# A change to a kernel

A Trainium2 kernel in raw Bass. Each change is traced through the code before it is run; then its result is given, and at the end why.

## The inputs

From the reference program:

~~~python
kernel_name = 'mk_conv_attn_hybrid_d4_conv_nhwc768_r4_7e69f8'
~~~

The reference program's inputs, by name, type and shape:

~~~text
x: float32 [8, 16, 16, 192]
L0_conv_qkv_w: float32 [192, 576]
L0_conv_qkv_b: float32 [576]
L0_conv_proj_w: float32 [192, 192]
L0_conv_proj_b: float32 [192]
L0_conv_rel_pos_h: float32 [27, 16]
L0_conv_rel_pos_w: float32 [27, 16]
L0_conv_norm1_w: float32 [192]
L0_conv_norm1_b: float32 [192]
L0_conv_norm2_w: float32 [192]
L0_conv_norm2_b: float32 [192]
L0_conv_fc1_w: float32 [192, 768]
L0_conv_fc1_b: float32 [768]
L0_conv_fc2_w: float32 [768, 192]
L0_conv_fc2_b: float32 [192]
L1_conv_w_qkv: float32 [192, 576]
L1_conv_b_qkv: float32 [576]
L1_conv_w_proj: float32 [192, 192]
L1_conv_b_proj: float32 [192]
L1_conv_rel_pos_h: float32 [63, 16]
L1_conv_rel_pos_w: float32 [63, 16]
L2_attn_W_kqv: float32 [192, 576]
L2_attn_b_kqv: float32 [576]
L2_attn_W_proj: float32 [192, 192]
L2_attn_b_proj: float32 [192]
L2_ffn_router_w: float32 [8, 192]
L2_ffn_w1: float32 [8, 512, 192]
L2_ffn_w2: float32 [8, 192, 512]
L3_attn_w_qkv: float32 [192, 576]
L3_attn_w_out: float32 [192, 192]
L3_attn_b_out: float32 [192]
L3_ffn_w_router: float32 [4, 192]
L3_ffn_gamma1: float32 [192]
L3_ffn_beta1: float32 [192]
L3_ffn_w1: float32 [1344, 192]
L3_ffn_b1: float32 [1344]
L3_ffn_w2: float32 [384, 960]
L3_ffn_b2: float32 [384]
~~~

## The kernel

This version passes the check below. Parts that the changes do not touch are left out, as marked.

~~~python
from contextlib import ExitStack
from itertools import chain
import numpy as np
import concourse.bass as bass
from concourse import mybir
F32 = mybir.dt.float32
BF16 = mybir.dt.bfloat16
ALU = mybir.AluOpType
ACT = mybir.ActivationFunctionType
AX = mybir.AxisListType
B, HH, WW, D = 8, 16, 16, 192
NTOK = HH * WW
HEADS, HD = 12, 16
QUADS, QH = 3, 4
IMGS = 2
TURNS = B // IMGS
T = IMGS * NTOK
TT = T // 128
CH = 96
WS = 14
NPAD = WS * WS
RR = 16
INNER = WS * WS
EDGE = NTOK - INNER
HALF0 = INNER // 2
EB = 2 * WS
MLP = 4 * D
NM = MLP // 128
# ... lines 29 to 35 left out
RING = 2
TURN_LAG, PV_LAG = 2, 3
P_RING = 3
VW = 2 * HD
WL = 2 * QUADS * 128 + D
class Attn:
    def __init__(self, name, scale, rel=0, pad=False, causal=False, act_keeps=False, pairs=False):
        self.name, self.scale, self.rel, self.pad, self.causal = name, scale, rel, pad, causal
        self.pairs = pairs
# ... lines 45 to 52 stand in the diff
PAIRS = 6
VALUE_LAG = 3
PAIR_STEPS = 10
class Signals:
    def __init__(self, nc, ctx, loop, names, per):
        self.sem = {n: ctx.enter_context(nc.semaphore(f"{loop}_{n}")) for n in names}
        self.per = {n: per.get(n, 1) for n in names}
        self.made = dict.fromkeys(names, 0)
class Port:
    def __init__(self, signals):
        self.s = signals
        self.seen = dict.fromkeys(signals.sem, 0)
        self.base = dict(self.seen)
        self.stage(0, 0)
        self.starting = True
    def stage(self, turn, coming=None, rounds=0, looping=False):
        self.turn, self.coming, self.rounds, self.looping = turn, coming, rounds, looping
        self.starting = False
        self.seen["dve_step"] = 0
    def next(self, name, n=1):
        self.seen[name] += n
        return self.s.sem[name], self.rounds * self.s.per[name] + self.seen[name]
    def passed(self, name, n):
        self.seen[name] += n
    def mark(self):
        self.base = dict(self.seen)
    def behind(self, name, n):
        return self.base[name] + n > self.seen[name]
    def to(self, name, n):
        return self.next(name, self.base[name] + n - self.seen[name])
    def ended(self, names, n):
        for name in names:
            self.seen[name] = self.base[name] + n
# ... lines 86 to 91 stand in the diff
NAMES = ["dve_step", "var_ready", "rstd_ready", "rows_ready", "turned", "xt0_ready", "xt1_ready", "q01_mm", "q2k0_mm",
         "k12_mm", "v_mm", "q01_ready", "q2k0_ready", "k12_ready", "v_ready", "rel_mm", "rel0_ready",
# ... lines 94 to 100 stand in the diff
        attend(i)
        while at < hops and at * steps < (i + 1) * hops:
            next(side, None)
            at += 1
    for _ in side:
        pass
# ... lines 107 to 111 left out
def round_a(q, run, jobs, more):
    a0, a1, a2, a3 = jobs
    run(q, L0, 1, a1(q, 0), 12)
    run(q, L1, 0, a1(q, 1), 12)
    run(q, L1, 1, a2(q, 0), 7)
    run(q, L2, 0, a2(q, 1), 7)
# ... lines 118 to 146 left out
    for hs, ws, at in parts:
# ... lines 148 to 155 left out
def program(nc, a, out, per):
    with ExitStack() as ctx:
        def sb(name, *shape, dt=F32):
            return ctx.enter_context(nc.sbuf_tensor(name, list(shape), dt))
        def sem(name):
            return ctx.enter_context(nc.semaphore(name))
        xall = sb("xall", 128, TURNS * TT, D)
        x = sb("x", 128, TT, D + 1)
        xn = sb("xn", 128, TT, D + 1)
        ou = sb("ou", 128, QUADS, NTOK)
        att = sb("att", 128, 2, D + 1)
        xt = sb("xt", CH + 1, 2, T)
        xp = sb("xp", CH + 1, 2, NTOK)
        qn = sb("qn", 128, QUADS, NTOK)
        qt = sb("qt", 128, IMGS, QUADS, NTOK)
        kz = sb("kz", 128, IMGS, 2, QUADS, NTOK)
        relt = sb("relt", 128, IMGS, QUADS, NTOK)
        ke = sb("ke", 128, IMGS, 2, QUADS, EDGE)
        negmax = sb("negmax", 128, P_RING, 2)
        v = sb("v", 128, IMGS, 3, HEADS, VW)
        ring = sb("ring", 128, 4 * 1024)
        p = ring[:, 0:P_RING * 512].rearrange("p (i k) -> p i k", i=P_RING)
# ... lines 178 to 183 stand in the diff
        mv = sb("mv", 128, TT, 2)
        ve = sb("ve", 128, 4)
        rstd = sb("rstd", 128, 4)
        nhalf = sb("nhalf", 128, 4)
        gsc = sb("gsc", CH + 1, 2)
# ... lines 189 to 204 left out
        gate = sb("gate", 128, IMGS, 2, E3)
        ones = sb("ones", 128, 128)
        order = sb("order", 128, E2)
        tri16 = sb("tri16", 128, 128, dt=BF16)
        ident16 = sb("ident16", 128, 128, dt=BF16)
        zone = sb("zone", 128, 4248)
        hid = zone[:, 0:NM * NTOK].rearrange("p (m t) -> p m t", m=NM)
        hids = [hid, relt[:, :, :, :].rearrange("p i s t -> p (i s) t")]
        z0 = NM * NTOK
        kpadz = zone[:, z0:z0 + 6 * NPAD].rearrange("p (c s k) -> p c s k", c=2, s=QUADS)
        hid2 = zone[:, 0:8 * T].rearrange("p (m t) -> p m t", m=8)
        lx = zone[:, z0:z0 + 772].rearrange("p (i d) -> p i d", i=TT)
        xg = zone[:, z0 + 772:z0 + 1544].rearrange("p (i d) -> p i d", i=TT)
# ... lines 218 to 224 stand in the diff
        moe2 = lw[:, 0:E2 * 4 * D].rearrange("p (e k n) -> p e k n", e=E2, k=4)
        rw = sb("rw", 128, 2 * E2 * I2)
# ... lines 227 to 237 stand in the diff
        ffn2a = rw[0:CH + 1, n3:n3 + 4 * D].rearrange("p (c f n) -> p c f n", c=2, f=2)
        cols = sb("cols", CH + 1, 2, 4)
        gb3 = sb("gb3", 128, 2, D)
        ident = sb("ident", 128, 128)
        par = sb("par", 128, 2, 2)
        vpad = sb("vpad", 98, HEADS, VW)
        winrow = sb("winrow", 128, EDGE)
# ... lines 245 to 247 left out
        rout = sb("rout", CH, 2, E2 + E3)
        ps = ctx.enter_context(nc.psum_tensor("ps", [128, 8, 512], F32))
        ld_x, ld_x_rest, ld_qkv, ld_rel, ld_rest, ld_b, ld_moe, ld_late, ld_ffn = (
            sem(n) for n in ("ld_x", "ld_x_rest", "ld_qkv", "ld_rel", "ld_rest", "ld_b", "ld_moe", "ld_late",
                          "ld_ffn"))
        set_up, const_ready, set_b, ffn2_summed = sem("set_up"), sem("const_ready"), sem("set_b"), sem("ffn2_summed")
        imp_in, imp_mm, imp_step, imp_done, stored = (sem("imp_in"), sem("imp_mm"), sem("imp_step"),
                                                      sem("imp_done"), sem("stored"))
        sa = Signals(nc, ctx, "a", NAMES, per.get("a", {}))
# ... lines 257 to 270 stand in the diff
        def turn_x(t):
            return xall[:, bass.ds(t * TT, TT), :]
        def image_x(t, im):
            return xall[:, bass.ds(t * TT + im * 2, 2), :]
        block = ctx.enter_context(nc.Block())
        @block.sync
        def _(sp):
            tokens = a["x"].rearrange("(t p) d -> p t d", p=128)
            sp.dma_start(xall[:, 0:TT, :], tokens[:, 0:TT, :]).then_inc(ld_x, 16)
            for dst, src in loads_qkv:
                sp.dma_start(dst, src).then_inc(ld_qkv, 16)
            for dst, src in loads_rel:
                sp.dma_start(dst, src).then_inc(ld_rel, 16)
# ... lines 284 to 296 stand in the diff
            with sp.Fori(0, TURNS) as t:
                sp.wait_ge(sbb.sem["turn_end"], (t + 1) * IMGS)
                sp.dma_start(out.rearrange("(t p) d -> p t d", p=128)[:, bass.ds(t * TT, TT), :],
                             turn_x(t)).then_inc(stored, 16)
            sp.wait_ge(stored, 16 * TURNS)
        @block.tensor
        def _(pe):
            def mm(o, w, m, start=True, stop=True):
                return pe.matmul(o, w, m, start=start, stop=stop)
            def turn_over(q, tiles):
                for c in range(2):
                    n = CH + c
                    at = 0
                    for z in tiles:
                        m = z.shape[0]
                        last = pe.transpose(ps[0:n, 6 + c, at:at + m], z[:, c * CH:c * CH + n], ident[0:m, 0:m])
                        at += m
# ... lines 314 to 319 left out
            def qkv(q, l, im):
# ... lines 321 to 357 left out
                if l.rel:
# ... lines 359 to 361 left out
                    for half in range(2):
# ... lines 363 to 365 left out
                        for k in range(8):
                            at = 8 * half + k
                            pe.matmul(oh_[:, :, k, :], rwt[:, 0, at % l.rel, :], qi[:, :, at, :],
                                      start=k == 0, stop=True, skip_group_check=True)
                        for k in range(8):
                            at = 8 * half + k
# ... lines 372 to 375 left out
            def attention(q, l, im):
# ... lines 377 to 381 left out
                def scores(i):
                    head, edge = l.tiles[i]
                    r, s, c = where(head)
                    if i >= RING:
                        if q.behind("exp_done", i - RING + 1):
                            pe.wait_ge(*q.to("exp_done", i - RING + 1))
                    bank = ps[:, i % RING, :]
# ... lines 389 to 396 left out
                    elif l.pad:
                        for half in range(2):
                            o = bank[0:HALF0, half * INNER:(half + 1) * INNER]
                            hs = slice(HALF0 * half, HALF0 * half + HALF0)
# ... lines 401 to 407 left out
                    else:
                        for half in range(2):
                            o = bank[:, half * NTOK:(half + 1) * NTOK]
                            hs = slice(128 * half, 128 * half + 128)
# ... lines 412 to 431 left out
                def turn_p(i):
                    if q.behind("exp_done", i + 1):
                        pe.wait_ge(*q.to("exp_done", i + 1))
                    if i >= 2:
                        if q.behind("pt_done", i - 1):
                            pe.wait_ge(*q.to("pt_done", i - 1))
# ... lines 438 to 443 left out
                def values(i):
                    head, edge = l.tiles[i]
                    if q.behind("pt_done", i + 1):
                        pe.wait_ge(*q.to("pt_done", i + 1))
# ... lines 448 to 450 left out
                    bank, t0 = (2, s * NTOK) if s < 2 else (5, 0)
                    todo = products(i)
                    for n_, (vv, c0, k, tok) in enumerate(todo):
                        last = mm(ps[32 * j:32 * j + 32, bank, t0 + tok:t0 + tok + k], vv,
                                  pt[0:vv.shape[0], i % PV_LAG, c0:c0 + k], n_ == 0, n_ == len(todo) - 1)
                    last.then_inc(*q.adds("pv_mm"))
                def step(i):
                    if i == 0:
                        if l.pad:
                            pe.wait_ge(const_ready, 1)
                            pe.wait_ge(*q.next("rel0_ready"))
                            pe.wait_ge(*q.next("rel1_ready"))
                            pe.wait_ge(*q.next("edge_ready"))
                        elif l.rel:
                            pe.wait_ge(*q.next("rel0_ready"))
                            pe.wait_ge(*q.next("rel1_ready"))
                        q.mark()
                    if i < n:
                        scores(i)
                    if TURN_LAG <= i < n + TURN_LAG:
                        turn_p(i - TURN_LAG)
                    if PV_LAG <= i:
                        values(i - PV_LAG)
                    if i == n + PV_LAG - 1:
# ... lines 475 to 481 stand in the diff
                            pe.wait_ge(*q.to("max_done", i))
                    if back is not None:
                        s2 = back // 2
                        if q.behind("shift_done", s2 + 1):
# ... lines 486 to 507 stand in the diff
                        pe.wait_ge(*q.to("max_done", 2 * s + 2))
                    for half in range(2):
                        last = pe.transpose(ps[:, 5, half * 128:half * 128 + 128], neg[:, s % 2, half, :], ident[:, :])
                    last.then_inc(*q.adds("neg_mm"))
                def values(s):
                    if q.behind("exp_done", 2 * s + 2):
# ... lines 514 to 525 stand in the diff
                    if front is not None or back is not None:
                        scores(front, back)
                    if i in (2, 4, 6):
                        shift(i // 2 - 1)
                    if i in (5, 7, 9):
                        values((i - 5) // 2)
                    if i == PAIR_STEPS - 1:
                        q.ended(("max_done", "exp_done"), PAIRS)
                        q.ended(("shift_done",), QUADS)
                return step
            def run(q, l, im, side, hops):
                if l.pairs:
                    slot(PAIR_STEPS, paired(q, l, im), side, hops)
                else:
                    slot(len(l.tiles) + PV_LAG, attention(q, l, im), side, hops)
# ... lines 541 to 551 left out
            def project(q, l, im):
                yield from turn_back(q)
                wait_xt(q)
                for i in range(2):
                    t0 = im * NTOK + i * 128
# ... lines 557 to 573 left out
            def gate_logits(q, w, im):
                n = w.shape[2]
                wait_xt(q)
                for i in range(2):
                    t0 = im * NTOK + i * 128
# ... lines 579 to 588 left out
            def side_a1(q, im):
# ... lines 590 to 605 left out
                mm(ps[0:CH, 6, NTOK:NTOK + 2], ggrp[:, :], gst[:, 0, :]).then_inc(*q.adds("stat_mm"))
                yield
                pe.wait_ge(*q.next("stat_ready"))
                mm(ps[0:CH, 6, NTOK + 2:NTOK + 4], ggrp[:, :], gst[:, 1, :]).then_inc(*q.adds("stat_mm"))
# ... lines 610 to 630 left out
            def side_b1(q, im):
# ... lines 632 to 638 left out
                for e in range(E3):
                    for half in range(2):
                        at = (e % 2) * NTOK + half * 128
# ... lines 642 to 663 left out
            def side_b2(q, im):
# ... lines 665 to 669 left out
                for i in range(2):
# ... lines 671 to 673 left out
                    for c in range(2):
                        t0 = im * NTOK + i * 128
# ... lines 676 to 690 left out
            mm(ps[:, 0, 0:E2], ones[:, :], imp[:, :]).then_inc(imp_mm, 1)
# ... lines 692 to 740 left out
            pe.wait_ge(ld_b, 16 * len(loads_b))
# ... lines 742 to 746 left out
            with pe.Fori(0, TURNS - 1) as t:
                q.stage(t, t + 1, t, True)
                round_b(q, run, jobs, True)
            q.stage(TURNS - 1, rounds=TURNS - 2)
            round_b(q, run, jobs, False)
        @block.scalar
        def _(act):
            def xt0(q, im, w=None):
                act.wait_ge(*q.next("turned", 1))
                q.passed("turned", 1)
                dst, src = xt[0:CH, 0, im * NTOK:(im + 1) * NTOK], ps[0:CH, 6, 0:NTOK]
                sc = {} if w is None else {"scale": cols[0:CH, 0, w:w + 1], "bias": cols[0:CH, 0, w + 1:w + 2]}
                f = ACT.Copy if w is None else ACT.Identity
                ins = act.activation(dst, src, f, **sc)
                if w == 0:
                    for z, pk in by_window(src, xp[0:CH, 0, :]):
                        ins = act.activation(pk, z, f, **sc)
                ins.then_inc(*q.adds("xt0_ready"))
# ... lines 765 to 771 stand in the diff
                act.wait_ge(*q.next("k12_mm"))
                if l.pairs:
                    ins = act.activation(kz[:, im, 0, 1:3, :].rearrange("p s t -> p (s t)"), ps[:, 6, :], ACT.Identity,
                                         scale=l.scale, bias=one16[:, 0:1])
                else:
                    for c in range(2):
                        ins = act.activation(kz[:, im, c, 1:3, :].rearrange("p s t -> p (s t)"), ps[:, 6, :],
# ... lines 779 to 781 left out
                if l.pad:
                    yield
                if l.rel:
                    for half in range(2):
                        act.wait_ge(*q.next("rel_mm"))
                        src = ps[0:64, 6 + half, 0:QUADS * 128].rearrange("p (s t) -> p s t", s=QUADS)
                        dst = relt[0:64, im, :, half * 128:(half + 1) * 128]
                        if l.pad:
                            n = 8 - 2 * half
                            src = src.rearrange("p s (h w) -> p s h w", h=8)[:, :, 0:n, 0:WS]
                            dst = relt[0:64, im, :, 8 * half * WS:(8 * half + n) * WS]
                            dst = dst.rearrange("p s (h w) -> p s h w", h=n)
                        ins = act.activation(dst, src, ACT.Copy)
                    ins.then_inc(*q.adds("rel0_ready"))
                    yield
            def attention(q, l):
                n = len(l.tiles)
                def keep_turned(i):
                    if q.behind("pt_mm", i + 1):
                        act.wait_ge(*q.to("pt_mm", i + 1))
                    if i >= PV_LAG:
                        if q.behind("pv_mm", i - PV_LAG + 1):
                            act.wait_ge(*q.to("pv_mm", i - PV_LAG + 1))
                    bank = ps[:, 3 + i % 2, :]
# ... lines 806 to 811 left out
                    ins.then_inc(*q.adds("pt_done"))
                def step(i):
# ... lines 814 to 817 left out
                    if i < n:
                        if q.behind("max_done", i + 1):
                            act.wait_ge(*q.to("max_done", i + 1))
# ... lines 821 to 823 left out
                        bank = ps[:, i % RING, :]
                        if l.tiles[i][1]:
                            parts = [(EDGE, 0, NTOK, 0)]
                        elif l.pad:
                            parts = [(HALF0, 0, INNER, 0), (HALF0, INNER, INNER, 1)]
                        elif l.causal:
# ... lines 830 to 832 left out
                        for m, at, k, c in parts:
                            ins = act.activation(p[0:m, i % P_RING, at:at + k], bank[0:m, at:at + k], ACT.Exp,
                                                 bias=negmax[0:m, i % P_RING, c:c + 1])
                        ins.then_inc(*q.adds("exp_done"))
                    if i == n + PV_LAG - 1:
                        act.wait_ge(*q.to("pv_mm", n))
                        quads01 = ps[:, 2, :].rearrange("p (s t) -> p s t", s=2)
                        quad2 = ps[:, 5, 0:NTOK].rearrange("p (s t) -> p s t", s=1)
                        for dst, src in ((ou[:, 0:2, :], quads01), (ou[:, 2:3, :], quad2)):
                            for z, pk in by_window(dst, src) if l.pad else [(dst, src)]:
                                ins = act.activation(z, pk, ACT.Copy)
# ... lines 844 to 850 stand in the diff
                    back = i - VALUE_LAG
                    if 0 <= back < PAIRS:
                        if q.behind("st_mm", back + 1):
                            act.wait_ge(*q.to("st_mm", back + 1))
# ... lines 855 to 863 stand in the diff
                        act.activation(ou[:, 2, :], ps[:, 5, NTOK:T], ACT.Copy).then_inc(*q.adds("at_ready"))
                        q.ended(("st_mm",), PAIRS)
                        q.ended(("pv_mm",), QUADS)
# ... lines 867 to 873 stand in the diff
                for m in range(0, NM, 2):
                    act.wait_ge(*q.next("fc1_mm"))
                    act.activation(z[:, m:m + 2, :].rearrange("p m t -> p (m t)"), ps[:, 6 + m // 2 % 2, :],
                                   func).then_inc(*q.adds("h_ready"))
                yield
            def gate_exp(q, im):
                act.wait_ge(*q.next("gate_in"))
                act.activation(ge[:, 2 * im:2 * im + 2, :], gl[:, 2 * im:2 * im + 2, :], ACT.Exp)\
# ... lines 882 to 1033 left out
        def _(dve):
# ... lines 1035 to 1057 left out
            def xt1(q, im, w=None):
                dve.wait_ge(*q.next("turned", 2))
                dst, src = xt[:, 1, im * NTOK:(im + 1) * NTOK], ps[0:CH + 1, 7, 0:NTOK]
# ... lines 1061 to 1069 left out
            def divide(q):
                dve.wait_ge(*q.next("back_mm"))
                z = ps[:, 6:8, 0:QUADS * 128].rearrange("p i (h d) -> p i h d", h=HEADS)
                dve.reciprocal(rsum[:, :, :], z[:, :, :, HD]).then_inc(*q.adds("dve_step"))
# ... lines 1074 to 1077 left out
            def qkv(q, l, im):
# ... lines 1079 to 1102 left out
                if l.rel:
# ... lines 1104 to 1109 left out
                    c0, c1 = (ps[64:128, b, 0:QUADS * 128].rearrange("p (s h w) -> p s h w", s=QUADS, h=HH)
                              for b in (6, 7))
                    if not l.pad:
                        dst = relt[64:128, im, :, :].rearrange("p s (h w) -> p s h w", h=HH)
# ... lines 1114 to 1117 left out
                    else:
# ... lines 1119 to 1122 left out
                        def edge(r, z, hs, ws, below):
                            at, n, w = (INNER + EB, 2, WW) if below else (INNER, WS, 2)
                            dst = relt[r, im, :, at:at + n * w].rearrange("p s (h w) -> p s h w", h=n)[:, :, hs, ws]
# ... lines 1126 to 1132 left out
                        dve.wait_ge(*q.next("rel0_ready"))
                        r0, r1 = (ps[lo, b, 0:QUADS * 128].rearrange("p (s h w) -> p s h w", s=QUADS, h=8)
# ... lines 1135 to 1138 left out
                    ins.then_inc(*q.adds("rel1_ready"))
                    yield
            def attention(q, l):
                n = len(l.tiles)
                def row_max(i):
                    if q.behind("sc_mm", i + 1):
                        dve.wait_ge(*q.to("sc_mm", i + 1))
                    bank = ps[:, i % RING, :]
# ... lines 1147 to 1156 left out
                    ins.then_inc(*q.adds("max_done"))
                def keep_turned(i):
                    if q.behind("pt_mm", i + 1):
                        dve.wait_ge(*q.to("pt_mm", i + 1))
                    if i >= PV_LAG:
                        if q.behind("pv_mm", i - PV_LAG + 1):
                            dve.wait_ge(*q.to("pv_mm", i - PV_LAG + 1))
                    bank = ps[:, 3 + i % 2, :]
                    if l.tiles[i][1]:
                        dve.tensor_copy(pt[0:EDGE, i % PV_LAG, 0:EDGE], bank[0:EDGE, 0:EDGE])
                        ins = dve.tensor_copy(pt[0:98, i % PV_LAG, EDGE:3 * EDGE], bank[0:98, EDGE:3 * EDGE])
                    else:
                        m, k = (HALF0, 4 * HALF0) if l.pad else (128, NTOK + 128 if l.causal else T)
                        ins = dve.tensor_copy(pt[0:m, i % PV_LAG, 0:k], bank[0:m, 0:k])
                    ins.then_inc(*q.adds("pt_done"))
                def step(i):
                    if i == 0:
                        q.mark()
                    if i < n:
                        row_max(i)
                    if TURN_LAG <= i < n + TURN_LAG and not l.act_keeps:
                        keep_turned(i - TURN_LAG)
# ... lines 1179 to 1196 stand in the diff
                        q.mark()
                    if i < PAIRS:
                        row_max(i)
                    if i in (2, 4, 6):
                        shift(i // 2 - 1)
                    if i == PAIR_STEPS - 1:
                        q.ended(("sc_mm",), PAIRS)
                        q.ended(("neg_mm",), QUADS)
# ... lines 1205 to 1211 stand in the diff
                dve.wait_ge(*q.next(name))
                dst = x[:, 2 * im:2 * im + 2, 0:D]
                return dve.tensor_tensor(dst, ps[:, 6, 0:2 * D].rearrange("p (i d) -> p i d", i=2), dst, ALU.add)
            def probabilities(q, n, im):
                i2 = slice(2 * im, 2 * im + 2)
                dve.wait_ge(*q.next("gate_mm"))
                lg = ps[:, 6, 0:2 * n].rearrange("p (i e) -> p i e", i=2)
                dve.tensor_reduce(gm[:, i2], lg, AX.X, ALU.max).then_inc(*q.adds("dve_step"))
                dve.wait_ge(*q.own("dve_step"))
                dve.tensor_tensor(gl[:, i2, 0:n], lg, gm[:, i2].unsqueeze(2).to_broadcast([128, 2, n]),
                                  ALU.subtract).then_inc(*q.adds("gate_in"))
                dve.wait_ge(*q.next("gate_exp"))
                dve.tensor_reduce(gs[:, i2], ge[:, i2, 0:n], AX.X, ALU.add).then_inc(*q.adds("dve_step"))
# ... lines 1225 to 1227 left out
                return gs[:, i2].unsqueeze(2).to_broadcast([128, 2, n])
# ... lines 1229 to 1237 left out
            def side_a1(q, im):
# ... lines 1239 to 1268 left out
                dve.tensor_tensor(gst[:, 1, :], gbi[0:CH, :], mv[0:CH, 0:2, 1], ALU.add).then_inc(*q.adds("stat_ready"))
                yield
                dve.wait_ge(*q.next("stat_mm"))
                dve.tensor_scalar(ve[0:CH, 0:2], gvar, 1e-5, None, ALU.add).then_inc(*q.adds("var_ready"))
# ... lines 1273 to 1278 left out
                dve.tensor_scalar(xt[:, 1, im * NTOK:(im + 1) * NTOK], ps[0:CH + 1, 7, 0:NTOK],
                                  gsc[:, 1:2], gbi[:, 1:2], ALU.mult, ALU.add).then_inc(*q.adds("xt1_ready"))
# ... lines 1281 to 1320 left out
            def side_b1(q, im):
# ... lines 1322 to 1356 left out
                dve.tensor_tensor(yb[:, i2, :], yb[:, i2, :], g3[:, 1], ALU.add).then_inc(*q.adds("dve_step"))
# ... lines 1358 to 1382 left out
            def side_b2(q, im):
                i2 = slice(2 * im, 2 * im + 2)
# ... lines 1385 to 1387 left out
                dve.tensor_tensor(x[:, i2, 0:D], x[:, i2, 0:D], lx[:, i2, 0:D], ALU.add).then_inc(*q.adds("dve_step"))
# ... lines 1389 to 1391 left out
                for e, (c0, c1) in enumerate(SEGS):
                    ins = dve.tensor_tensor(yb[:, i2, c0:c1],
                                            ps[:, 6, 0:2 * D].rearrange("p (i d) -> p i d", i=2)[:, :, c0:c1],
                                            gate[:, im, :, e:e + 1].to_broadcast([128, 2, c1 - c0]), ALU.mult)
                ins.then_inc(*q.adds("dve_step"))
                dve.wait_ge(*q.own("dve_step"))
                dve.tensor_tensor(image_x(q.turn, im), x[:, i2, 0:D], yb[:, i2, :], ALU.add)\
# ... lines 1399 to 1404 stand in the diff
            dve.memset(ones16[:, :], 1.0)
            for e in range(E2):
                dve.memset(order[:, e:e + 1], float(E2 - e))
            for z in (x, xn, att):
# ... lines 1409 to 1414 left out
            dve.memset(v[:, :, :, :, HD:VW], 1.0).then_inc(set_up, 1)
# ... lines 1416 to 1418 left out
            q = Port(sa)
# ... lines 1420 to 1422 left out
            with dve.Fori(0, TURNS - 1) as t:
                q.stage(t, t + 1, t, True)
                dve.sem_clear(q.s.sem["dve_step"])
                round_a(q, run, jobs, True)
            q.stage(TURNS - 1, rounds=TURNS - 2)
            dve.sem_clear(q.s.sem["dve_step"])
            round_a(q, run, jobs, False)
            dve.wait_ge(sa.sem["turn_end"], TURNS * IMGS)
# ... lines 1431 to 1436 left out
            dve.tensor_scalar(imp[:, :], rrun[:, :], 1.0, 0.01, ALU.add, ALU.add).then_inc(imp_step, 1)
# ... lines 1438 to 1444 left out
            def gates(q):
# ... lines 1446 to 1449 left out
                for k in range(2):
                    dve.tensor_reduce(gm[:, :], cw[:, :, :], AX.X, ALU.max).then_inc(*q.adds("dve_step"))
# ... lines 1452 to 1457 left out
                    dve.tensor_reduce(gm[:, :], oh[:, k], AX.X, ALU.max).then_inc(*q.adds("dve_step"))
# ... lines 1459 to 1466 left out
                dve.tensor_tensor(oh[:, 2], oh[:, 0], oh[:, 1], ALU.add).then_inc(*q.adds("dve_step"))
# ... lines 1468 to 1474 left out
                dve.tensor_reduce(gs[:, :], cw[:, :, :], AX.X, ALU.add).then_inc(*q.adds("dve_step"))
# ... lines 1476 to 1482 left out
            def experts(q, more):
# ... lines 1484 to 1486 left out
                for e in range(E2):
                    dve.wait_ge(*q.next("fc2_mm"))
                    for i in range(TT):
                        dst = x[:, i, 0:D]
# ... lines 1491 to 1502 left out
            q = Port(sm)
# ... lines 1504 to 1506 left out
            q.passed("acc_done", 2)
            q.passed("fc2_mm", 2)
            over(q)
            with dve.Fori(0, TURNS - 1) as t:
                q.stage(t, t + 1, t, True)
                dve.sem_clear(q.s.sem["dve_step"])
                experts(q, True)
            q.stage(TURNS - 1, rounds=TURNS - 2)
            dve.sem_clear(q.s.sem["dve_step"])
# ... lines 1516 to 1522 stand in the diff
            dve.wait_ge(ld_b, 16 * len(loads_b))
            q = Port(sbb)
            start_b(q, run, jobs)
            dve.wait_ge(ld_ffn, 16 * len(loads_ffn))
            dve.tensor_tensor(ffn2[:, :, 0, :], ffn2[:, :, 0, :], ffn2[:, :, 1, :], ALU.add)
            dve.tensor_tensor(ffn2a[:, :, 0, :], ffn2a[:, :, 0, :], ffn2a[:, :, 1, :], ALU.add)\
                .then_inc(ffn2_summed, 1)
            with dve.Fori(0, TURNS - 1) as t:
                q.stage(t, t + 1, t, True)
                dve.sem_clear(q.s.sem["dve_step"])
                round_b(q, run, jobs, True)
            q.stage(TURNS - 1, rounds=TURNS - 2)
            dve.sem_clear(q.s.sem["dve_step"])
            round_b(q, run, jobs, False)
        return {"a": sa.made, "m": sm.made, "b": sbb.made}
def attention_weights(w, b):
    o = np.zeros((CH + 1, 2, WL), np.float32)
# ... lines 1540 to 1558 left out
        for axis, table in enumerate((rh, rw)):
            o[j, 0:HD, axis, :, j, 0:n] = table[idx].transpose(2, 0, 1)
    return o.reshape(128, -1)
def constants():
# ... lines 1563 to 1565 left out
    e1, e0 = np.zeros((2, 2, RR, NTOK), np.float32)
    e1[0, h, t] = e1[1, w, t] = 1
    e0[0, h % WS, t] = e0[1, w % WS, t] = 1
    edge = np.concatenate([t.reshape(HH, WW)[0:WS, WS:].ravel(), t[WS * WW:]])
    a, b = np.divmod(np.arange(NPAD), WS)
    ee = np.zeros((2, RR, EDGE + NPAD), np.float32)
    ee[:, :, 0:EDGE] = e0[:, :, edge]
    ee[0, a, EDGE + np.arange(NPAD)] = ee[1, b, EDGE + np.arange(NPAD)] = 1
    winrow = np.zeros((2, QH, RR, EDGE), np.float32)
    for n in range(4):
        row = n // 2, WS + n % 2
        real_h, real_w = (WS if n // 2 == 0 else HH - WS), (WS if n % 2 == 0 else WW - WS)
        ee[row][0:EDGE] = window[edge] != n
        ee[row][EDGE:] = (a < real_h) & (b < real_w)
        winrow[n // 2, :, WS + n % 2] = np.where(window[edge] == n, MASKED, 0)
    i = np.arange(128)
    c = np.arange(CH) // 6
    even = (i // 32 % 2 == 0).astype(np.float32)
    one16 = (i % 32 == HD).astype(np.float32).reshape(128, 1)
    par = np.stack([even, 1 - even], 1)
    par = np.stack([par * np.float32(L0.scale), par * np.float32(L3.scale)], 1).astype(np.float32)
# ... lines 1587 to 1593 stand in the diff
def by_head(z):
    o = np.zeros((2, QH, RR, QH, z.shape[2]), np.float32)
    for j in range(QH):
        o[:, j, :, j] = z
    return o.reshape(128, -1)
def kernel(**inputs):
    import concourse.bacc as bacc
    from concourse.bass_utils import run_bass_kernel_spmd as run
    i = {n: np.asarray(z) for n, z in inputs.items()}
    a = constants()
    a["x"] = i["x"].reshape(B * NTOK, D)
    l0 = attention_weights(i["L0_conv_qkv_w"], i["L0_conv_qkv_b"])
    l1 = attention_weights(i["L1_conv_w_qkv"], i["L1_conv_b_qkv"])
    perm = np.r_[D:2 * D, 0:D, 2 * D:3 * D]
    l2 = attention_weights(i["L2_attn_W_kqv"][:, perm], i["L2_attn_b_kqv"][perm])
    l3 = attention_weights(i["L3_attn_w_qkv"], None)
    a["wp"] = np.stack([by_chunk(i[w], i[b]) for w, b in (("L0_conv_proj_w", "L0_conv_proj_b"),
# ... lines 1611 to 1643 left out
    per = {}
    for _ in range(2):
        nc = bacc.Bacc("TRN2", target_bir_lowering=False, num_devices=1)
        aps = {n: nc.dram_tensor("in_" + n, z.shape, F32, kind="ExternalInput").ap() for n, z in a.items()}
        out = nc.dram_tensor("out", (B * NTOK, D), F32, kind="ExternalOutput").ap()
        per = program(nc, aps, out, per)
    r = run(nc, [{"in_" + n: z for n, z in a.items()}], core_ids=[0])
    return r.results[0]["out"].reshape(B, HH, WW, D)
~~~

## The check

Each version is built for the chip and then run in the instruction-level simulator with its race detector on. The run must end, and the outputs must be finite and agree with the reference within bounds. A version can fail by a data race, a semaphore race, a deadlock, NaN or inf, wrong values, a read of memory that it has not written, or a refusal by the build. The simulator fills memory that was never written with NaN and refuses most reads of bytes that still belong to an earlier tile.

## Change 1, to the kernel above

~~~diff
--- before.py
+++ after.py
@@ -45,8 +45,8 @@
         self.tiles = [(h, e) for h in range(HEADS) for e in range(2)] if pad else [(h, 0) for h in range(HEADS)]
         self.act_keeps = act_keeps
 L0 = Attn("l0", HD ** -0.5, rel=WS, pad=True)
-L1 = Attn("l1", HD ** -0.5, rel=HH)
-L2 = Attn("l2", HD ** -0.5, causal=True, act_keeps=True)
+L1 = Attn("l1", HD ** -0.5, rel=HH, pairs=True)
+L2 = Attn("l2", HD ** -0.5, causal=True, pairs=True)
 L3 = Attn("l3", D ** -0.5, pairs=True)
 L4 = Attn("l4", HD ** -0.5, pairs=True)
 LAYERS = L0, L1, L2, L3
@@ -86,6 +86,9 @@
     def adds(self, name):
         self.s.made[name] += self.looping
         return self.s.sem[name], 1
+    def lands(self, name):
+        self.s.made[name] += 16 * self.looping
+        return self.s.sem[name], 16
     def own(self, name):
         self.seen[name] += 1
         return self.s.sem[name], self.seen[name]
@@ -94,7 +97,7 @@
          "rel1_ready", "edge_ready", "sc_mm", "max_done", "exp_done", "pt_mm", "pt_done", "pv_mm", "at_ready",
          "back_mm", "div_done", "proj_mm", "fc1_mm", "h_ready", "fc2_mm", "acc_done", "stat_ready", "stat_mm",
          "gate_mm", "gate_in", "gate_exp", "choice_in", "choice_mm", "turn_end", "waited"]
-NAMES_B = NAMES + ["neg_mm", "shift_done", "st_mm"]
+NAMES += ["neg_mm", "shift_done", "st_mm", "strips_in"]
 def slot(steps, attend, side, hops):
     at = 0
     for i in range(steps):
@@ -178,6 +181,12 @@
         pt = ring[:, P_RING * 512:(P_RING + PV_LAG) * 512].rearrange("p (i k) -> p i k", i=PV_LAG)
         pk = ring[:, :].rearrange("p (i j k q) -> p i j k q", i=4, j=2, k=2)
         neg = sb("neg", 128, 2, 2, 128)
+        qm = sb("qm", 128, QUADS, NTOK)
+        early = sb("early", 128, 2 * MLP + NM * D + IMGS * QUADS * NTOK)
+        fc1 = early[0:CH + 1, 0:2 * MLP].rearrange("p (c n) -> p c n", c=2)
+        fc2 = early[:, 2 * MLP:2 * MLP + NM * D].rearrange("p (m n) -> p m n", m=NM)
+        strips = early[:, 2 * MLP + NM * D:].rearrange("p (i s t) -> p i s t", i=IMGS, s=QUADS)
+        lw2 = early[0:CH + 1, 0:4 * WL].rearrange("p (l c n) -> p l c n", l=2, c=2)
         one16 = sb("one16", 128, 1)
         pall = sb("pall", 128, TURNS * TT, E2)
         stats = sb("stats", 128, TT, 6)
@@ -218,7 +227,6 @@
         yb = zone[:, z0 + 1544:z0 + 2312].rearrange("p (i d) -> p i d", i=TT)
         lw = sb("lw", 128, max(3 * 2 * WL, E2 * 4 * D))
         wp = sb("wp", CH + 1, len(LAYERS), 2, D)
-        lw2 = sb("lw2", CH + 1, 2, 2, WL)
         wts = {n: lw[0:CH + 1, i * 2 * WL:(i + 1) * 2 * WL].rearrange("p (c n) -> p c n", c=2)
                for i, n in enumerate(("l0", "l1", "l2"))}
         wts |= {"l3": lw2[:, 0], "l4": lw2[:, 1]}
@@ -227,11 +235,10 @@
         n0, n1 = 2 * WS * QH * RR, 2 * HH * QH * RR
         relw = {"l0": rw[:, 0:n0].rearrange("p (a h n) -> p a h n", a=2, h=WS),
                 "l1": rw[:, n0:n0 + n1].rearrange("p (a h n) -> p a h n", a=2, h=HH)}
-        ez0, ez1, eze = (rw[:, n0 + n1 + i * QH * NTOK:n0 + n1 + (i + 1) * QH * NTOK]
-                         .rearrange("p (c k) -> p c k", c=QH) for i in range(3))
+        ez0, eze = (rw[:, n0 + n1 + i * QH * NTOK:n0 + n1 + (i + 1) * QH * NTOK]
+                    .rearrange("p (c k) -> p c k", c=QH) for i in range(2))
+        es1 = rw[:, n0 + n1 + 2 * QH * NTOK:n0 + n1 + 2 * QH * NTOK + NTOK]
         moe1 = rw[0:CH, :].rearrange("p (c e i) -> p c e i", c=2, e=E2)
-        fc1 = sb("fc1", CH + 1, 2, MLP)
-        fc2 = sb("fc2", 128, NM, D)
         n2, n3 = 2 * MLP, 2 * MLP + NM * 2 * D
         ffn1 = rw[0:CH + 1, 0:n2].rearrange("p (c n) -> p c n", c=2)
         ffn2 = rw[:, n2:n3].rearrange("p (m f n) -> p m f n", m=NM, f=2)
@@ -257,14 +264,14 @@
         sm = Signals(nc, ctx, "m", ["dve_step", "var_ready", "rstd_ready", "rows_ready", "turned", "xt0_ready",
                                     "xt1_ready", "fc1_mm", "h_ready", "fc2_mm", "acc_done", "turn_end", "waited"],
                      per.get("m", {}))
-        sbb = Signals(nc, ctx, "b", NAMES_B, per.get("b", {}))
+        sbb = Signals(nc, ctx, "b", NAMES, per.get("b", {}))
         loads_qkv = [(ident[:, :], a["ident"]), (cols[:, :, :], a["cols"]), (par[:, :, :], a["par"]),
                      (one16[:, :], a["one16"]), (wts["l0"], a["lw0"])]
         loads_rel = [(rw[:, 0:n0], a["relw0"]), (winrow[:, :], a["winrow"]), (ez0, a["ez0"]), (eze, a["eze"]),
                      (kpadz, a["kpadz"]), (vpad[:, :, :], a["vpad"]), (tri[:, :], a["tri"])]
         loads_rest = [(fc1[:, :, :], a["fc1"]), (fc2[:, :, :], a["fc2"]), (fc2b[:, :], a["fc2b"]),
                       (ggrp[:, :], a["ggrp"]), (wts["l1"], a["lw1"]), (rw[:, n0:n0 + n1], a["relw1"]),
-                      (ez1, a["ez1"]), (wts["l2"], a["lw2"]), (rout[:, :, :], a["rout"]),
+                      (es1, a["es1"]), (wts["l2"], a["lw2"]), (rout[:, :, :], a["rout"]),
                       (wp[:, :, :, :], a["wp"])]
         loads_b = [(lw2[:, :, :, :], a["lwb"]), (gb3[:, :, :], a["gb3"]), (ties[:, :, :], a["ties"])]
         loads_ffn = [(ffn1, a["ffn1"]), (ffn2, a["ffn2"]), (ffn2a, a["ffn2a"])]
@@ -284,13 +291,32 @@
             for dst, src in loads_rest:
                 sp.dma_start(dst, src).then_inc(ld_rest, 16)
             sp.dma_start(xall[:, TT:, :], tokens[:, TT:, :]).then_inc(ld_x_rest, 16)
-            for dst, src in loads_b:
-                sp.dma_start(dst, src).then_inc(ld_b, 16)
+            def stripes(q):
+                for im in range(IMGS):
+                    sp.wait_ge(*q.next("rel0_ready"))
+                    sp.wait_ge(*q.next("rel1_ready"))
+                    for j in range(QH):
+                        for axis in range(2):
+                            sp.dma_start(strips[32 * j + RR * axis:32 * j + RR * (axis + 1), im, :, :],
+                                         relt[64 * axis + RR * j:64 * axis + RR * (j + 1), im, :, :])\
+                                .then_inc(*q.lands("strips_in"))
+                q.passed("rel0_ready", IMGS)
+                q.passed("rel1_ready", IMGS)
+            q = Port(sa)
+            q.passed("rel0_ready", IMGS)
+            q.passed("rel1_ready", IMGS)
+            with sp.Fori(0, TURNS - 1) as t:
+                q.stage(t, t + 1, t, True)
+                stripes(q)
+            q.stage(TURNS - 1, rounds=TURNS - 2)
+            stripes(q)
             sp.wait_ge(sa.sem["proj_mm"], (TURNS - 1) * 3 * IMGS + 2 * IMGS)
             sp.dma_start(moe1, a["moe1"]).then_inc(ld_moe, 16)
             sp.dma_start(moe2[:, 0:EARLY], a["moe2"][:, 0:EARLY]).then_inc(ld_moe, 16)
             sp.wait_ge(sa.sem["proj_mm"], TURNS * 3 * IMGS)
             sp.dma_start(moe2[:, EARLY:], a["moe2"][:, EARLY:]).then_inc(ld_late, 16)
+            for dst, src in loads_b:
+                sp.dma_start(dst, src).then_inc(ld_b, 16)
             sp.wait_ge(sm.sem["turn_end"], TURNS)
             for dst, src in loads_ffn:
                 sp.dma_start(dst, src).then_inc(ld_ffn, 16)
@@ -475,7 +501,17 @@
                         q.ended(("exp_done", "pt_done"), n)
                 return step
             def paired(q, l, im):
-                qm = qn
+                def masks(i, back):
+                    wide = [128, 2, 128]
+                    for j in range(2):
+                        if i is not None:
+                            pe.matmul(ps[:, j, :].rearrange("p (f k) -> p f k", f=2)[:, :, 0:128], ident16[:, :],
+                                      tri16[:, :].unsqueeze(1).to_broadcast(wide), start=True, stop=False,
+                                      skip_group_check=True)
+                        if back is not None:
+                            pe.matmul(ps[:, 2 + j, :].rearrange("p (f k) -> p f k", f=2)[:, :, 0:128], tri16[:, :],
+                                      ident16[:, :].unsqueeze(1).to_broadcast(wide), start=True, stop=False,
+                                      skip_group_check=True)
                 def scores(i, back):
                     if i is not None:
                         if i and q.behind("max_done", i):
@@ -486,22 +522,42 @@
                             pe.wait_ge(*q.to("shift_done", s2 + 1))
                         if back and q.behind("exp_done", back):
                             pe.wait_ge(*q.to("exp_done", back))
-                    for half in range(2):
+                    if l.causal:
+                        masks(i, back)
+                    todo = [(half, part) for half in range(2) for part in range(2 if l.rel else 1)]
+                    for half, part in todo:
                         hs = slice(half * 128, half * 128 + 128)
                         cs = slice(half * NTOK, (half + 1) * NTOK)
+                        first, end = part == 0, part == 1 or not l.rel
                         if i is not None:
                             for j in range(2):
                                 r0 = 32 * (2 * (i % 2) + j)
-                                r = slice(r0, r0 + HD)
-                                last = mm(ps[:, j, cs], qt[r, im, i // 2, hs], kz[r, im, 0, i // 2, :])
-                            if half:
+                                r, rr = slice(r0, r0 + HD), slice(r0, r0 + 32)
+                                if l.causal:
+                                    ks = slice(0, 128 + 128 * half)
+                                    last = pe.matmul(ps[:, j, half * 128:half * 256 + 128], qt[r, im, i // 2, hs],
+                                                     kz[r, im, 0, i // 2, ks], start=False, stop=True,
+                                                     skip_group_check=True)
+                                elif part:
+                                    last = mm(ps[:, j, cs], strips[rr, im, i // 2, hs], es1[rr, :], False, True)
+                                else:
+                                    last = mm(ps[:, j, cs], qt[r, im, i // 2, hs], kz[r, im, 0, i // 2, :], True, end)
+                            if (half, part) == todo[-1]:
                                 last.then_inc(*q.adds("sc_mm"))
                         if back is not None:
                             for j in range(2):
                                 r0 = 32 * (2 * (back % 2) + j)
-                                r = slice(r0, r0 + HD + 1)
-                                last = mm(ps[:, 2 + j, cs], kz[r, im, 0, s2, hs], qm[r, s2, :])
-                            if half:
+                                r, rr = slice(r0, r0 + HD + 1), slice(r0, r0 + 32)
+                                if l.causal:
+                                    qs = slice(half * 128, NTOK)
+                                    last = pe.matmul(ps[:, 2 + j, half * NTOK:NTOK + half * 128],
+                                                     kz[r, im, 0, s2, hs], qm[r, s2, qs], start=False, stop=True,
+                                                     skip_group_check=True)
+                                elif part:
+                                    last = mm(ps[:, 2 + j, cs], es1[rr, hs], strips[rr, im, s2, :], False, True)
+                                else:
+                                    last = mm(ps[:, 2 + j, cs], kz[r, im, 0, s2, hs], qm[r, s2, :], True, end)
+                            if (half, part) == todo[-1]:
                                 last.then_inc(*q.adds("st_mm"))
                 def shift(s):
                     if q.behind("max_done", 2 * s + 2):
@@ -514,12 +570,15 @@
                         pe.wait_ge(*q.to("exp_done", 2 * s + 2))
                     bank, t0 = (4, s * NTOK) if s < 2 else (5, NTOK)
                     for k in range(2):
+                        c0 = 128 * k if l.causal else 0
                         for j in range(QH):
-                            last = mm(ps[32 * j:32 * j + 32, bank, t0:t0 + NTOK], v[:, im, k, s * QH + j, :],
-                                      pk[:, (2 * s + j // 2) % 4, j % 2, k, :], k == 0, k == 1)
+                            last = mm(ps[32 * j:32 * j + 32, bank, t0 + c0:t0 + NTOK], v[:, im, k, s * QH + j, :],
+                                      pk[:, (2 * s + j // 2) % 4, j % 2, k, 0:NTOK - c0], k == 0, k == 1)
                     last.then_inc(*q.adds("pv_mm"))
                 def step(i):
                     if i == 0:
+                        if l.rel:
+                            pe.wait_ge(*q.next("strips_in", 16 * 2 * QH))
                         q.mark()
                     front, back = i if i < PAIRS else None, i - VALUE_LAG
                     back = back if 0 <= back < PAIRS else None
@@ -765,7 +824,7 @@
             def qkv(q, l, im):
                 sc = 1 if l is L3 else 0
                 act.wait_ge(*q.next("q01_mm"))
-                dst = qn[:, :, :] if l.pad else qt[:, im]
+                dst = qn if l.pad else qt[:, im]
                 act.activation(dst[:, 0:2, :].rearrange("p s t -> p (s t)"), ps[:, 6, :], ACT.Copy)\
                     .then_inc(*q.adds("q01_ready"))
                 yield
@@ -844,7 +903,8 @@
                         ins.then_inc(*q.adds("at_ready"))
                         q.ended(("max_done", "pt_mm", "pv_mm"), n)
                 return step
-            def paired(q):
+            def paired(q, l):
+                k = NTOK + 128 if l.causal else T
                 def step(i):
                     if i == 0:
                         q.mark()
@@ -855,9 +915,8 @@
                         if back >= 4:
                             if q.behind("pv_mm", (back - 4) // 2 + 1):
                                 act.wait_ge(*q.to("pv_mm", (back - 4) // 2 + 1))
-                        act.activation(pk[:, back % 4].rearrange("p j k q -> p (j k q)"),
-                                       ps[:, 2:4, :].rearrange("p b k -> p (b k)"), ACT.Exp)\
-                            .then_inc(*q.adds("exp_done"))
+                        act.activation(pk[:, back % 4].rearrange("p j k q -> p j (k q)")[:, :, 0:k],
+                                       ps[:, 2:4, 0:k], ACT.Exp).then_inc(*q.adds("exp_done"))
                     if i == PAIR_STEPS - 1:
                         act.wait_ge(*q.to("pv_mm", QUADS))
                         act.activation(ou[:, 0:2, :].rearrange("p s t -> p (s t)"), ps[:, 4, :], ACT.Copy)
@@ -867,7 +926,7 @@
                 return step
             def run(q, l, im, side, hops):
                 if l.pairs:
-                    slot(PAIR_STEPS, paired(q), side, hops)
+                    slot(PAIR_STEPS, paired(q, l), side, hops)
                 else:
                     slot(len(l.tiles) + PV_LAG, attention(q, l), side, hops)
             def hidden(q, z, func):
@@ -1179,18 +1238,23 @@
                     if i == n + PV_LAG - 1:
                         q.ended(("sc_mm", "pt_mm", "pv_mm"), n)
                 return step
-            def paired(q, im):
+            def paired(q, l, im):
                 def row_max(i):
                     if q.behind("sc_mm", i + 1):
                         dve.wait_ge(*q.to("sc_mm", i + 1))
                     s = i // 2
                     at = neg[:, s % 2].rearrange("p f (j c) -> p j f c", j=QH)[:, 2 * (i % 2):2 * (i % 2) + 2, :, HD]
-                    dve.tensor_reduce(at, ps[:, 0:2, :].rearrange("p j (f k) -> p j f k", f=2), AX.X, ALU.max,
-                                      negate=True).then_inc(*q.adds("max_done"))
+                    if l.causal:
+                        dve.tensor_reduce(at[:, :, 0], ps[:, 0:2, 0:128], AX.X, ALU.max, negate=True)
+                        dve.tensor_reduce(at[:, :, 1], ps[:, 0:2, 128:384], AX.X, ALU.max, negate=True)\
+                            .then_inc(*q.adds("max_done"))
+                    else:
+                        dve.tensor_reduce(at, ps[:, 0:2, :].rearrange("p j (f k) -> p j f k", f=2), AX.X, ALU.max,
+                                          negate=True).then_inc(*q.adds("max_done"))
                 def shift(s):
                     if q.behind("neg_mm", s + 1):
                         dve.wait_ge(*q.to("neg_mm", s + 1))
-                    dve.tensor_tensor(qn[:, s, :], ps[:, 5, 0:NTOK], qt[:, im, s, :], ALU.add)\
+                    dve.tensor_tensor(qm[:, s, :], ps[:, 5, 0:NTOK], qt[:, im, s, :], ALU.add)\
                         .then_inc(*q.adds("shift_done"))
                 def step(i):
                     if i == 0:
@@ -1205,7 +1269,7 @@
                 return step
             def run(q, l, im, side, hops):
                 if l.pairs:
-                    slot(PAIR_STEPS, paired(q, im), side, hops)
+                    slot(PAIR_STEPS, paired(q, l, im), side, hops)
                 else:
                     slot(len(l.tiles) + PV_LAG, attention(q, l), side, hops)
             def residual(q, name, im):
@@ -1399,6 +1463,7 @@
                     .then_inc(*q.adds("turn_end"))
                 dve.wait_ge(*q.next("turn_end"))
                 yield
+            dve.memset(neg[:, :, :, :], 0.0)
             dve.memset(nhalf[:, :], -0.5)
             dve.memset(ve[:, :], 1.0)
             dve.memset(ones[:, :], 1.0)
@@ -1516,7 +1581,6 @@
             experts(q, False)
             for z in (lx, xg):
                 dve.memset(z[:, :, D:D + 1], 1.0)
-            dve.memset(neg[:, :, :, :], 0.0)
             dve.memset(gl[:, :, :], 0.0).then_inc(set_b, 1)
             dve.wait_ge(set_b, 1)
             jobs = side_b0, side_b1, side_b2
@@ -1587,7 +1651,8 @@
     all_ones = np.ones((128, 128))
     ties = np.stack([np.hstack([i[:, None] < i[None, :], all_ones]),
                      np.hstack([all_ones, i[:, None] > i[None, :]])], 1).astype(np.float32)
-    return {"ez0": by_head(e0), "ez1": by_head(e1), "eze": by_head(ee), "winrow": winrow.reshape(128, EDGE),
+    return {"ez0": by_head(e0), "es1": np.tile(e1.reshape(2 * RR, NTOK), (QH, 1)), "eze": by_head(ee),
+            "winrow": winrow.reshape(128, EDGE),
             "par": par, "one16": one16, "ties": ties, "tri": np.where(i[None, :] > i[:, None], MASKED, 0).astype(np.float32),
             "ident": np.eye(128, dtype=np.float32),
             "ggrp": np.where(c[:, None] == c[None, :], 1 / 6, 0).astype(np.float32)}
~~~

### Trace

1. Hunks in order.
- `L1` and `L2` become `pairs=True`; `act_keeps` drops from L2.
- `lands` adds 16 per DMA. `NAMES` gains `neg_mm`, `shift_done`, `st_mm`, `strips_in`.
- New `qm`. New `early`, holding `fc1`, `fc2`, `strips` and, as an alias, `lw2`; their own tensors go. `ez1` becomes `es1`.
- SP gets `stripes`, and `loads_b` moves after the phase-a waits.
- PE `paired` gains `masks` (banks 0-3), a rel part, causal column ranges and a `strips_in` wait.
- ACT: `qn` only for pad; `paired` has a narrower exp for causal.
- DVE: two reduces for causal; shift writes `qm`; the `neg` memset moves to the start.
- The host supplies `es1`.

2. Space: `early` is 1536+1152+1536 = 4224 floats and `qm` 768, together 19968 bytes. Removed: `lw2` 3840, `fc1` 1536, `fc2` 1152 floats, together 26112 bytes. The total shrinks.

3. Does `lw2` (columns 0:3840 of `early`) land on live data? It covers `fc1`, `fc2` and 1152 columns of `strips`. Its DMA now follows `sp.wait_ge(sa.sem["proj_mm"], TURNS * 3 * IMGS)`, which is 24, the last projection of phase a. `strips` is read by L1, before L2's projection. `fc1`/`fc2` serve the MLP, whose exact place is in left-out lines; the printed `stat_mm` code in `side_a1` suggests it precedes L2. PE matmuls complete in program order by the Trainium skill's TensorE page, so those reads end before the 24th increment. Nothing found here.

4. Are the rel strips the right rows? `relt[64*axis + 16*j + r]` goes to `strips[32*j + 16*axis + r]`; `es1` is the 32 rows of `e1` tiled four times. The contraction over `rr` = 32 rows at 32·(2(i%2)+j) pairs them. For `back`, `es1[rr, hs]` by `strips[rr, im, s2, :]` is the transpose. The values agree.

5. Causal columns. Forward: half 0 at 0:128, half 1 at `128:384`; masks cover 0:128 and 256:384, the two diagonal blocks. The mask's `start=True` clears the bank's bits, so columns 128:256, not written by it, are overwritten by the `start=False` product, and diagonal blocks accumulate. The second mask matmul is in a different bank. Transposed: half 0 at 0:256, half 1 at 256:384, diagonals again 0:128 and 256:384; `tri16` as weights and identity moving gives tri[q,k] at [k,q]. ACT takes 0:384; `pk[..., 1, 0:128]` is keys 128:256 by queries 128:256 and is written to `t0+128`. Masks stand after the `max_done`, `shift_done` and `exp_done` waits. Legal and consistent.

6. DVE for causal: `at[:, :, 0]` from columns 0:128, `at[:, :, 1]` from 128:384, with the increment on the second. The Vector queue is strict FIFO, so the first reduce is covered. `neg` is zeroed at the very start of the DVE program, before its first use.

7. Ring hand-over L0 to L1: ACT writes `pk` slot 0 over `p` 0 and 1. At L0's end ACT waits `q.to("pv_mm", n)`, after every transpose and product. L2 to L0: ACT waited `pv_mm` for QUADS; DVE's first `pt` write waits L0's `pt_mm`, which is behind the earlier `values` on PE. Ordered.

8. `strips_in`: 8 DMAs of 16 per image, 128; PE waits `16 * 2 * QH` = 128, then 256, per loop 256 by `lands`. Could image 1's DMAs fill image 0's count? They need `rel0_ready` of L1 image 1, whose rel matmuls come from `a1(q, 1)`, run in the slot of L1 image 0, after PE's step 0 wait. So the count is sound, and the next `relt` write also follows a `rel_mm` issued after PE's wait.

9. SP counts of `rel0_ready`: made per turn are 4 (L0 twice, L1 twice). SP passes 2, waits 3 and 4, passes 2; final turn 2·4+7 = 15 and 16. These are L1's increments of turn 3. Correct.

10. PE counts of `rel0_ready`: the removed path is L1 in `attention`, where `elif l.rel:` did `q.next("rel0_ready")` and `q.next("rel1_ready")`. L1 now goes to `paired`, whose step 0 has only `pe.wait_ge(*q.next("strips_in", 16 * 2 * QH))` and `q.mark()`. Does anything else advance PE's `seen` by L1's two? `stage` resets only `dve_step`; `ended` names other semaphores; no `q.passed("rel0_ready", …)` is added on PE. The unchanged lines were balanced with L1's `next` counted.

11. By hand, ACT still makes 4 per loop (`adds` in `qkv` for `l.rel`), so `per` = 4. `round_a` begins with L0 image 1, so L0 image 0 of turn 0 runs before the loop: PE waits 1. Loop t=0: L0 image 1 waits 0+2, right. L1: none. L0 image 0 of turn 1 (its `run` is in the left-out part of the round, as the start of the round implies) waits 0+3, but its own increment is the fifth. At t=2 it waits 11, needing 13. In the last round L0 image 1 waits 2·4+4 = 12 where its increment is number 14. `rel1_ready` has the same shortfall.

12. Is the low wait already met? Yes: PE passed L1 image 1's `strips_in`, so both semaphores stood at 4 or more. So step 0 of L0 image 0 on turn 1 does not wait for ACT's `relt[0:64]` or DVE's `relt[64:128]` writes.

13. Does another wait cover it? `const_ready` is long met. `edge_ready` is counted for L0 only, and its producer is in left-out lines; whether it follows the `relt` writes is not shown. `rel1_ready` is incremented at the end of DVE's `if l.rel` block, after `rel0_ready`, the only printed signal for those writes. L0's scores read `relt` of that image, and the next side work reuses banks 6 and 7 that ACT and DVE read for `relt`. On the printed lines nothing orders them.

14. Weighing: the layout, masks, counts on SP and aliases hold. The missing advance of `rel0_ready`/`rel1_ready` on PE makes vacuous the waits of L0 image 0 on later turns and of L0 image 1 in the last round. The increments of each semaphore come from one engine in order, so it should appear as PE's read of `relt` (or bank 6/7 reuse) unordered with ACT's and DVE's accesses, rather than as a semaphore race; stale values would come after. The forecast is a data race, unless the unseen `edge_ready` covers it.

Verdict before the run: it fails with a data race (chance of passing: 17 in 100).

### Result

The version failed with a data race.

~~~text
PsumBankConflict: PSUM bank conflict (core 0): PE WRITE(ps) and the earlier PE WRITE(ps) both use PSUM bank 0, partitions 0-31, and nothing orders them: the earlier instruction is PE instruction #711 and engine PE is only synchronized with PE instructions through #704. PSUM collision: two Tensor Engine matmuls from different row tiles (stationary operands at SBUF partitions 64 and 0, tiling mode 32x128) write the same PSUM bank quadrant (partitions 0-127 and 0-127) without ordering. The PE array runs different row tiles of one tiling mode concurrently; on trn2 this is NRT error 1004 (PSUM_COLLISION) at 4 or more fp32 columns per matmul and silently wrong sums at 1-2 columns.
Prior Instruction I-1246 :  PE Matmult out=[dt.float32@ps_set+256:[[4096, 128], [1, 256]]] in=[dt.float32@rw_set+530176:[[8192, 32], [1, 256]], dt.float32@early_set+273152:[[4224, 32], [1, 128]]] start_tensor_calc=False stop_tensor_calc=True tile_size=(32, 128) tile_position=(64, 0) 
Current Instruction I-1259 :  PE Matmult wait:S[a_max_done]>=R[PE_tmp_1256] out=[dt.float32@ps_set:[[4096, 128], [1, 256]]] in=[dt.float32@kz_set+256:[[3072, 16], [1, 256]], dt.float32@qt_set+256:[[1536, 16], [1, 128]]] start_tensor_calc=True stop_tensor_calc=False tile_size=(32, 128) tile_position=(0, 0) 
~~~

## Trying a fix

PE instruction #711 writes bank 0 from row tile 64, so it is pair 1; the current matmul, from row tile 0 at `qt_set+256`, is pair 2. Its wait on `a_max_done` should cover #711, yet PE is synchronized only through #704. DVE adds 24 to `max_done` in L0, but PE's `attention` ends only `exp_done` and `pt_done`, so L1's targets are 24 too low. Making L1 paired in phase a set this off. Each engine must count increments of both forms. The same slip stands twice more: paired ACT omits six `max_done`, paired DVE three `pv_mm`. Step 10's separate shortfall of `rel0_ready` and `rel1_ready` also needs mending; restoring both waits in step 0 matches the old counts. Mending the counts keeps the pairing.

~~~diff
--- before.py
+++ after.py
@@ -499,5 +499,5 @@
                         values(i - PV_LAG)
                     if i == n + PV_LAG - 1:
-                        q.ended(("exp_done", "pt_done"), n)
+                        q.ended(("max_done", "exp_done", "pt_done"), n)
                 return step
             def paired(q, l, im):
@@ -579,4 +579,6 @@
                     if i == 0:
                         if l.rel:
+                            pe.wait_ge(*q.next("rel0_ready"))
+                            pe.wait_ge(*q.next("rel1_ready"))
                             pe.wait_ge(*q.next("strips_in", 16 * 2 * QH))
                         q.mark()
@@ -922,5 +924,5 @@
                         act.activation(ou[:, 0:2, :].rearrange("p s t -> p (s t)"), ps[:, 4, :], ACT.Copy)
                         act.activation(ou[:, 2, :], ps[:, 5, NTOK:T], ACT.Copy).then_inc(*q.adds("at_ready"))
-                        q.ended(("st_mm",), PAIRS)
+                        q.ended(("max_done", "st_mm"), PAIRS)
                         q.ended(("pv_mm",), QUADS)
                 return step
@@ -1266,5 +1268,5 @@
                     if i == PAIR_STEPS - 1:
                         q.ended(("sc_mm",), PAIRS)
-                        q.ended(("neg_mm",), QUADS)
+                        q.ended(("neg_mm", "pv_mm"), QUADS)
                 return step
             def run(q, l, im, side, hops):
~~~

With L0's 24 counted on PE, the wait of pair 2 needs the row maximum of pair 1, which follows that pair's last matmul. ACT and DVE enter the next L0 with full counts, and the restored waits keep `rel0_ready` and `rel1_ready` at four per turn. No tensor or increment is added. The risk is a second fault behind the first: a count in a left-out line, the aliases in `early`, or PSUM group rules in the causal products. The counts balance, so passing is likelier. Chance of passing: 72 in 100.

The patched version passed the check.

The run confirms the four edits together; none was tested alone, and no chip ran them. The patch cures the fault and keeps both layers paired. "24 too low" is false for L1: two L0 images come first, so in the loop its targets were 48 too low. The restored `rel0_ready` and `rel1_ready` waits add no order, since SP passes the same counts before the DMAs behind `strips_in`; advancing both counts there would do.

## Why change 1 failed

A wait for at least a count orders only what its target counts, so PE has to count every earlier `max_done`, whichever layer made it. Before the change phase a ran no paired layer, so PE's `paired` waits on `max_done` ran only in phase b, which is all paired. A chip is harmed: DVE may find its scores overwritten.

The trace in hindsight. The outcome was reached by a wrong cause: step 14 expected "PE's read of `relt` (or bank 6/7 reuse) unordered with ACT's and DVE's accesses", but the message names two PE writes of bank 0.

Step 5 relied on "Masks stand after the `max_done`, `shift_done` and `exp_done` waits" and called the part "Legal and consistent". The `max_done` wait stands there but in the loop was met 48 increments early. No step counted `max_done` on PE or ACT, or `pv_mm` on DVE.

Steps 10 to 12 recount correctly: 3 against 5, 11 against 13, 12 against 14. That shortfall in the counts is real in the code; the patched version removes it by restoring both waits in PE's `paired`. Whether another wait covers it is not shown, and whether it alone would fail was not run. The place of L0 image 0 in the round (step 11), `edge_ready` (step 13) and the MLP's place (step 3) rested on left-out lines.

To carry over. When a layer moves to another code path that shares counted semaphores, recount for each engine every semaphore that either path waits on, including increments made by the layers on the other path.
